# Graph convolution, adjacency-masked attention with projection, and layer normalisations per batch

A Trainium2 kernel in raw Bass, and a series of changes to it. Each change is traced through the code, then its result is given.

The kernel runs three blocks in which every engine has its own instruction stream, ordered only by counting semaphores. The first block loads the adjacency matrix and the weights, splits them into F32R high and low parts, and builds `mask_bias` from the zeros of `adj`. The second block loops over the batches: the PE multiplies by adjacency and `w0`, DVE, GpSimd and ACT normalise the rows into `u`, and the sync queue stores `u` and the two parts of its transpose in DRAM. The third block loads those parts, forms q, k and v, and runs 16 attention steps per batch through score banks, transpose banks and `probs`. Projection, two further normalisations and the store of the previous batch are interleaved with those steps, and most wait thresholds are a batch term plus a step term.

## The inputs

The reference program's inputs, by name, type and shape:

~~~text
x: float32 [32, 512, 512]
adj: float32 [512, 512]
L0_gnn_weight: float32 [512, 512]
L0_gnn_bias: float32 [512]
L1_gnn_w_qkv: float32 [512, 1536]
L1_gnn_w_proj: float32 [512, 512]
L1_gnn_b_proj: float32 [512]
L1_gnn_ln_gamma: float32 [512]
L1_gnn_ln_beta: float32 [512]
~~~

## The kernel

This version passes the check below.

~~~python
from contextlib import ExitStack
import concourse.bass as bass
from concourse import mybir
F32 = mybir.dt.float32
F32R = mybir.dt.float32r
BF16 = mybir.dt.bfloat16
ALU = mybir.AluOpType
ACT = mybir.ActivationFunctionType
P = 128
EPS = 1e-5
MASKED = -1.0e30
def graph_layers(nc, x, adj, w0, b0, wqkv, wproj, bproj, gamma, beta, out):
    B, N, D = x.shape
    T = N // P
    HEAD = 64
    PAIRS = D // (2 * HEAD)
    SCALE = float(HEAD) ** -0.5
    assert N == 512 and D == 512 and T == 4 and PAIRS == 4
    u_dram = nc.dram_tensor("u_rows", [B, N, D], F32, kind="Internal").ap()
    uth_dram = nc.dram_tensor("ut_hi", [B, P, T, N], F32, kind="Internal").ap()
    utl_dram = nc.dram_tensor("ut_lo", [B, P, T, N], F32, kind="Internal").ap()
    def rows(m):
        return m.rearrange("(t p) d -> p t d", p=P)
    def f32(ap):
        return ap.bitcast(F32)
    with ExitStack() as whole:
        def keep(name, shape, dt):
            return whole.enter_context(nc.sbuf_tensor(name, shape, dt))
        w_hi = keep("w_hi", [P, 4, T, D], F32R)
        w_lo = keep("w_lo", [P, 4, T, D], F32R)
        mask_bias = keep("mask_bias", [P, T, N], BF16)
        ident = keep("ident", [P, P], F32)
        half_neg = keep("half_neg", [P, 1], F32)
        bproj_row = keep("bproj_row", [P, D], F32)
        gamma_row = keep("gamma_row", [P, D], F32)
        beta_row = keep("beta_row", [P, D], F32)
        psum = [whole.enter_context(nc.psum_tensor(f"bank{i}", [P, 512], F32)) for i in range(8)]
        with ExitStack() as first:
            def sb(name, shape, dt):
                return first.enter_context(nc.sbuf_tensor(name, shape, dt))
            def sem(name):
                return first.enter_context(nc.semaphore(name))
            adjt_hi = sb("adjt_hi", [P, T, N], F32R)
            adjt_lo = sb("adjt_lo", [P, T, N], F32R)
            w0_hi = sb("w0_hi", [P, T, D], F32R)
            w0_lo = sb("w0_lo", [P, T, D], F32R)
            b0_row = sb("b0_row", [P, 1, D], F32)
            x_in = sb("x_in", [P, T, D], F32)
            xb = sb("xb", [P, T, D], F32)
            x_hi = sb("x_hi", [P, T, D], F32R)
            x_lo = sb("x_lo", [P, T, D], F32R)
            yt_hi = sb("yt_hi", [P, T, N], F32R)
            yt_lo = sb("yt_lo", [P, T, N], F32R)
            res = sb("res", [P, 2, D], F32)
            u = sb("u", [P, T, D], F32)
            ut_hi = sb("ut_hi_sb", [P, T, N], F32R)
            ut_lo = sb("ut_lo_sb", [P, T, N], F32R)
            stats = sb("stats", [P, T, 6], F32)
            mean_var = sb("mean_var", [P, T, 2], F32)
            var_eps = sb("var_eps", [P, T], F32)
            rstd = sb("rstd", [P, T], F32)
            shift = sb("shift", [P, T], F32)
            stage = [x_in, xb, u]
            ident_made = sem("ident_made")
            rows_in = sem("rows_in")
            chunk_in = [sem(f"chunk_in{i}") for i in range(3)]
            hi_made = sem("hi_made")
            lo_made = sem("lo_made")
            adj_turned = sem("adj_turned")
            adjt_hi_made = sem("adjt_hi_made")
            adjt_lo_made = sem("adjt_lo_made")
            mask_made = sem("mask_made")
            sources = [rows(adj), rows(w0)] + [rows(wqkv[:, i * D:(i + 1) * D]) for i in range(3)] + [rows(wproj)]
            parts = [None, (w0_hi[:], w0_lo[:])] + [(w_hi[:, i], w_lo[:, i]) for i in range(4)]
            with nc.Block() as block:
                @block.sync
                def _(sp):
                    for c in range(6):
                        if c == 3:
                            sp.wait_ge(adj_turned, T)
                            sp.wait_ge(mask_made, 1)
                        elif c > 3:
                            sp.wait_ge(lo_made, c - 3)
                        sp.dma_start(stage[c % 3][:], sources[c]).then_inc(chunk_in[c % 3], 16)
                    for row, src in ((b0_row[:, 0, :], b0), (bproj_row[:], bproj), (gamma_row[:], gamma),
                                     (beta_row[:], beta)):
                        sp.dma_start(row, src.partition_broadcast(P)).then_inc(rows_in, 16)
                    sp.wait_ge(rows_in, 64)
                @block.gpsimd
                def _(pool):
                    pool.memset(half_neg[:], -0.5)
                    pool.memset(ident[:], 0.0).then_inc(ident_made, 1)
                    pool.wait_ge(ident_made, 1)
                    pool.affine_select(out=ident[:], in_=ident[:], compare_op=ALU.not_equal, fill=1.0, base=0,
                                       pattern=[[-1, P]], channel_multiplier=1).then_inc(ident_made, 1)
                @block.tensor
                def _(pe):
                    pe.wait_ge(ident_made, 2)
                    pe.wait_ge(chunk_in[0], 16)
                    for m in range(T):
                        for n in range(T):
                            last = pe.transpose(psum[m][:, n * P:(n + 1) * P], stage[0][:, n, m * P:(m + 1) * P],
                                                ident[:])
                        last.then_inc(adj_turned, 1)
                @block.scalar
                def _(act):
                    for m in range(T):
                        act.wait_ge(adj_turned, m + 1)
                        act.activation(adjt_hi[:, m, :], psum[m][:], ACT.Copy).then_inc(adjt_hi_made, 1)
                    for c in range(1, 6):
                        act.wait_ge(chunk_in[c % 3], 16 * (c // 3 + 1))
                        act.activation(parts[c][0], stage[c % 3][:], ACT.Copy).then_inc(hi_made, 1)
                @block.vector
                def _(dve):
                    dve.wait_ge(chunk_in[0], 16)
                    dve.tensor_scalar(mask_bias[:], stage[0][:], 0.0, MASKED, ALU.is_equal, ALU.mult)\
                        .then_inc(mask_made, 1)
                    for m in range(T):
                        dve.wait_ge(adjt_hi_made, m + 1)
                        dve.tensor_tensor(adjt_lo[:, m, :], psum[m][:], f32(adjt_hi[:, m, :]), ALU.subtract)\
                            .then_inc(adjt_lo_made, 1)
                    for c in range(1, 6):
                        dve.wait_ge(hi_made, c)
                        dve.tensor_tensor(parts[c][1], stage[c % 3][:], f32(parts[c][0]), ALU.subtract)\
                            .then_inc(lo_made, 1)
            x_loaded = sem("x_loaded")
            xhi_made = sem("xhi_made")
            xlo_made = sem("xlo_made")
            xb_made = sem("xb_made")
            yz_done = sem("yz_done")
            yhi_made = sem("yhi_made")
            ylo_made = sem("ylo_made")
            res_made = sem("res_made")
            stats_made = sem("stats_made")
            mean_made = sem("mean_made")
            eps_added = sem("eps_added")
            rstd_made = sem("rstd_made")
            shift_made = sem("shift_made")
            u_made = sem("u_made")
            u_turned = sem("u_turned")
            uthi_made = sem("uthi_made")
            utlo_made = sem("utlo_made")
            u_stored = sem("u_stored")
            ut_stored = sem("ut_stored")
            yz_bank = psum[0:4]
            turn_bank = psum[4:6]
            with nc.Block() as block:
                @block.sync
                def _(sp):
                    def store_ut(b):
                        sp.wait_ge(utlo_made, b * 4 + 4)
                        sp.dma_start(uth_dram[b], f32(ut_hi[:])).then_inc(ut_stored, 16)
                        sp.dma_start(utl_dram[b], f32(ut_lo[:])).then_inc(ut_stored, 16)
                    def store_u(b):
                        sp.wait_ge(u_made, b * 4 + 4)
                        sp.dma_start(rows(u_dram[b]), u[:]).then_inc(u_stored, 16)
                    def load_x(b):
                        sp.wait_ge(xb_made, b)
                        sp.wait_ge(xlo_made, b)
                        sp.dma_start(x_in[:], rows(x[b])).then_inc(x_loaded, 16)
                    sp.dma_start(x_in[:], rows(x[0])).then_inc(x_loaded, 16)
                    load_x(1)
                    store_u(0)
                    with sp.Fori(1, B - 1, 1) as b:
                        load_x(b + 1)
                        store_ut(b - 1)
                        store_u(b)
                    store_ut(B - 2)
                    store_u(B - 1)
                    store_ut(B - 1)
                    sp.wait_ge(u_stored, 16 * B)
                    sp.wait_ge(ut_stored, 32 * B)
                @block.gpsimd
                def _(pool):
                    def batch(b, first=False):
                        pool.wait_ge(x_loaded, b * 16 + 16)
                        if not first:
                            pool.wait_ge(res_made, b * 4)
                        pool.tensor_tensor(xb[:], x_in[:], b0_row[:].to_broadcast((P, T, D)), ALU.add)\
                            .then_inc(xb_made, 1)
                        for j in range(T):
                            pool.wait_ge(eps_added, b * 4 + (j + 1))
                            pool.tensor_tensor(rstd[:, j:j + 1], var_eps[:, j:j + 1], half_neg[:], ALU.pow)\
                                .then_inc(rstd_made, 1)
                    batch(0, first=True)
                    with pool.Fori(1, B, 1) as b:
                        batch(b)
                @block.tensor
                def _(pe):
                    def y(b, j, first=False):
                        bank = yz_bank[j]
                        if j == 0:
                            pe.wait_ge(xlo_made, b + 1)
                        if not first:
                            pe.wait_ge(res_made, b * 4 + (j - 3))
                        n = 0
                        for a, c in ((x_hi, adjt_hi), (x_hi, adjt_lo), (x_lo, adjt_hi)):
                            for m in range(T):
                                last = pe.matmul(bank[:], a[:, m, j * P:(j + 1) * P], c[:, m, :],
                                                 start=n == 0, stop=n == 11)
                                n += 1
                        last.then_inc(yz_done, 1)
                    def z(b, j):
                        bank = yz_bank[j]
                        for m in range(T):
                            if j == 0:
                                pe.wait_ge(ylo_made, b * 4 + (m + 1))
                            for i, (a, c) in enumerate(((yt_hi, w0_hi), (yt_hi, w0_lo), (yt_lo, w0_hi))):
                                last = pe.matmul(bank[:], a[:, m, j * P:(j + 1) * P], c[:, m, :],
                                                 start=m == 0 and i == 0, stop=m == 3 and i == 2)
                        last.then_inc(yz_done, 1)
                    def turn(b, j, free=True):
                        pe.wait_ge(u_made, b * 4 + (j + 1))
                        if free:
                            pe.wait_ge(utlo_made, b * 4 + (j - 1))
                        for d in range(T):
                            last = pe.transpose(turn_bank[j % 2][:, d * P:(d + 1) * P], u[:, j, d * P:(d + 1) * P],
                                                ident[:])
                        last.then_inc(u_turned, 1)
                    def batch(b, first=False):
                        y(b, 0, first)
                        y(b, 1, first)
                        if not first:
                            turn(b - 1, 3)
                        y(b, 2, first)
                        y(b, 3, first)
                        z(b, 0)
                        z(b, 1)
                        turn(b, 0, free=not first)
                        z(b, 2)
                        turn(b, 1, free=not first)
                        z(b, 3)
                        turn(b, 2)
                    batch(0, first=True)
                    with pe.Fori(1, B, 1) as b:
                        batch(b)
                    turn(B - 1, 3)
                @block.scalar
                def _(act):
                    def x_hi_part(b):
                        act.wait_ge(x_loaded, b * 16 + 16)
                        act.activation(x_hi[:], x_in[:], ACT.Copy).then_inc(xhi_made, 1)
                    def y_hi_part(b, j):
                        act.wait_ge(yz_done, b * 8 + (j + 1))
                        act.activation(yt_hi[:, j, :], yz_bank[j][:], ACT.Copy).then_inc(yhi_made, 1)
                    def normalise(b, j):
                        act.wait_ge(shift_made, b * 4 + (j + 1))
                        act.activation(u[:, j, :], res[:, j % 2, :], ACT.Identity, bias=shift[:, j:j + 1],
                                       scale=rstd[:, j:j + 1]).then_inc(u_made, 1)
                    def ut_hi_part(b, j):
                        act.wait_ge(u_turned, b * 4 + (j + 1))
                        act.activation(ut_hi[:, :, j * P:(j + 1) * P],
                                       turn_bank[j % 2][:].rearrange("p (d n) -> p d n", d=T), ACT.Copy)\
                            .then_inc(uthi_made, 1)
                    def batch(b, first=False, last=False):
                        y_hi_part(b, 0)
                        y_hi_part(b, 1)
                        if not first:
                            ut_hi_part(b - 1, 3)
                        y_hi_part(b, 2)
                        y_hi_part(b, 3)
                        if not last:
                            x_hi_part(b + 1)
                        if not first:
                            act.wait_ge(u_stored, b * 16)
                            act.wait_ge(u_turned, b * 4)
                        normalise(b, 0)
                        normalise(b, 1)
                        if not first:
                            act.wait_ge(ut_stored, b * 32)
                        ut_hi_part(b, 0)
                        normalise(b, 2)
                        ut_hi_part(b, 1)
                        normalise(b, 3)
                        ut_hi_part(b, 2)
                    x_hi_part(0)
                    batch(0, first=True)
                    with act.Fori(1, B - 1, 1) as b:
                        batch(b)
                    batch(B - 1, last=True)
                    ut_hi_part(B - 1, 3)
                @block.vector
                def _(dve):
                    def x_lo_part(b):
                        dve.wait_ge(xhi_made, b + 1)
                        dve.tensor_tensor(x_lo[:], x_in[:], f32(x_hi[:]), ALU.subtract).then_inc(xlo_made, 1)
                    def y_lo_part(b, j):
                        dve.wait_ge(yhi_made, b * 4 + (j + 1))
                        dve.tensor_tensor(yt_lo[:, j, :], yz_bank[j][:], f32(yt_hi[:, j, :]), ALU.subtract)\
                            .then_inc(ylo_made, 1)
                    def row_stats(b, j, free=True):
                        dve.wait_ge(yz_done, b * 8 + (j + 5))
                        if j == 0:
                            dve.wait_ge(xb_made, b + 1)
                        if free:
                            dve.wait_ge(u_made, b * 4 + (j - 1))
                        dve.tensor_tensor(res[:, j % 2, :], yz_bank[j][:], xb[:, j, :], ALU.add)\
                            .then_inc(res_made, 1)
                        dve.wait_ge(res_made, b * 4 + (j + 1))
                        dve.bn_stats(stats[:, j, :], res[:, j % 2, :]).then_inc(stats_made, 1)
                        dve.wait_ge(stats_made, 1)
                        dve.wait_ge(stats_made, b * 4 + (j + 1))
                        dve.bn_aggr(mean_var[:, j, :], stats[:, j, :]).then_inc(mean_made, 1)
                        dve.wait_ge(mean_made, b * 4 + (j + 1))
                        dve.tensor_scalar(var_eps[:, j:j + 1], mean_var[:, j, 1:2], EPS, None, ALU.add)\
                            .then_inc(eps_added, 1)
                    def row_shift(b, j):
                        dve.wait_ge(rstd_made, b * 4 + (j + 1))
                        dve.tensor_scalar(shift[:, j:j + 1], mean_var[:, j, 0:1], rstd[:, j:j + 1], -1.0,
                                          ALU.mult, ALU.mult).then_inc(shift_made, 1)
                    def ut_lo_part(b, j):
                        dve.wait_ge(uthi_made, b * 4 + (j + 1))
                        cols = slice(j * P, (j + 1) * P)
                        dve.tensor_tensor(ut_lo[:, :, cols], turn_bank[j % 2][:].rearrange("p (d n) -> p d n", d=T),
                                          f32(ut_hi[:, :, cols]), ALU.subtract).then_inc(utlo_made, 1)
                    def batch(b, first=False, last=False):
                        y_lo_part(b, 0)
                        y_lo_part(b, 1)
                        if not first:
                            ut_lo_part(b - 1, 3)
                        y_lo_part(b, 2)
                        y_lo_part(b, 3)
                        if not last:
                            x_lo_part(b + 1)
                        for j in range(T):
                            row_stats(b, j, free=j >= 2 or not first)
                            row_shift(b, j)
                            if j > 0:
                                ut_lo_part(b, j - 1)
                    x_lo_part(0)
                    batch(0, first=True)
                    with dve.Fori(1, B - 1, 1) as b:
                        batch(b)
                    batch(B - 1, last=True)
                    ut_lo_part(B - 1, 3)
        with ExitStack() as second:
            def sb(name, shape, dt):
                return second.enter_context(nc.sbuf_tensor(name, shape, dt))
            def sem(name):
                return second.enter_context(nc.semaphore(name))
            xt_hi = sb("xt_hi", [P, T, N], F32R)
            xt_lo = sb("xt_lo", [P, T, N], F32R)
            q_hi = sb("q_hi", [P, PAIRS, N], F32R)
            q_lo = sb("q_lo", [P, PAIRS, N], F32R)
            k_hi = sb("k_hi", [P, PAIRS, N], F32R)
            k_lo = sb("k_lo", [P, PAIRS, N], F32R)
            v = sb("v", [P, T, 2 * PAIRS, 2, HEAD], F32R)
            probs = sb("probs", [P, 2, 2, N], F32)
            pt_hi = sb("pt_hi", [P, 2, T, N], F32R)
            pt_lo = sb("pt_lo", [P, 2, T, N], F32R)
            ot_hi = sb("ot_hi", [P, PAIRS, N], F32R)
            ot_lo = sb("ot_lo", [P, PAIRS, N], F32R)
            ot = sb("ot", [P, N], F32)
            o = sb("o", [P, T, D], F32)
            t = sb("t", [P, D], F32)
            bias_row = sb("bias_row", [P, 4, 2], F32)
            sums = sb("sums", [P, 4, 2], F32)
            inv_sums = sb("inv_sums", [P, 4, 2], F32)
            stats = sb("o_stats", [P, T, 2, 6], F32)
            mean_var = sb("o_mean_var", [P, T, 2, 2], F32)
            var_eps = sb("o_var_eps", [P, T, 2], F32)
            rstd = sb("o_rstd", [P, T, 2], F32)
            shift = sb("o_shift", [P, T, 2], F32)
            s_bank, t_bank, o_bank, g_bank = psum[0:2], psum[2:4], psum[4:6], psum[6:8]
            STEPS = PAIRS * T
            STRIP = 32
            scores_made = sem("scores_made")
            max_found = sem("max_found")
            exp_made = sem("exp_made")
            inv_made = sem("inv_made")
            probs_made = sem("probs_made")
            probs_turned = sem("probs_turned")
            pthi_made = sem("pthi_made")
            ptlo_made = sem("ptlo_made")
            pv_done = sem("pv_done")
            ot_half = sem("ot_half")
            ot_summed = sem("ot_summed")
            othi_made = sem("othi_made")
            otlo_made = sem("otlo_made")
            xt_loaded = sem("xt_loaded")
            qkv_done = sem("qkv_done")
            qkvhi_made = sem("qkvhi_made")
            qkvlo_made = sem("qkvlo_made")
            proj_done = sem("proj_done")
            o_made = sem("o_made")
            stats_made = [sem(f"o_stats_made{i}") for i in range(2)]
            mean_made = [sem(f"o_mean_made{i}") for i in range(2)]
            eps_added = [sem(f"o_eps_added{i}") for i in range(2)]
            rstd_made = [sem(f"o_rstd_made{i}") for i in range(2)]
            shift_made = [sem(f"o_shift_made{i}") for i in range(2)]
            ln_made = sem("ln_made")
            gamma_done = sem("gamma_done")
            beta_done = sem("beta_done")
            o_added = sem("o_added")
            u_loaded = sem("u_loaded")
            u_added = sem("u_added")
            y_made = sem("y_made")
            y_stored = sem("y_stored")
            QK = 2 * PAIRS
            unit_step = [4 + (12 * (i + 1) + 7) // 8 - 1 for i in range(QK)]
            ln_step = {2 + 3 * n: n for n in range(T)}
            with nc.Block() as block:
                @block.sync
                def _(sp):
                    def load_xt(b, first=False):
                        if not first:
                            sp.wait_ge(qkv_done, b * 12)
                        sp.dma_start(f32(xt_hi[:]), uth_dram[b]).then_inc(xt_loaded, 16)
                        sp.dma_start(f32(xt_lo[:]), utl_dram[b]).then_inc(xt_loaded, 16)
                    def finish(b):
                        for n in range(T):
                            sp.wait_ge(o_added, b * 4 + (n - 3))
                            sp.dma_start(o[:, n, :], u_dram[b - 1, n * P:(n + 1) * P, :]).then_inc(u_loaded, 16)
                            sp.wait_ge(y_made, b * 4 + (n - 3))
                            sp.dma_start(out[b - 1, n * P:(n + 1) * P, :], o[:, n, :]).then_inc(y_stored, 16)
                    load_xt(0, first=True)
                    load_xt(1)
                    with sp.Fori(1, B - 1, 1) as b:
                        load_xt(b + 1)
                        finish(b)
                    finish(B - 1)
                    finish(B)
                    sp.wait_ge(y_stored, 64 * B)
                @block.gpsimd
                def _(pool):
                    def normalise(b, k):
                        pool.wait_ge(inv_made, b * STEPS + (k + 1))
                        strip, rest = slice(0, STRIP), slice(STRIP, N)
                        pool.tensor_tensor(probs[:, k % 2, 0, strip], probs[:, k % 2, 0, strip],
                                           inv_sums[:, k % 4, 0:1].to_broadcast((P, STRIP)), ALU.mult)
                        for a, cols in ((0, rest), (1, slice(0, N))):
                            pool.tensor_scalar(probs[:, k % 2, a, cols], probs[:, k % 2, a, cols],
                                               inv_sums[:, k % 4, a:a + 1], 0.0, ALU.mult, ALU.add)\
                                .then_inc(probs_made, 1)
                    def power(b, n, i):
                        pool.wait_ge(eps_added[i], b * 4 + (n - 3))
                        pool.tensor_tensor(rstd[:, n, i:i + 1], var_eps[:, n, i:i + 1], half_neg[:], ALU.pow)\
                            .then_inc(rstd_made[i], 1)
                    def times_gamma(b, n):
                        pool.wait_ge(ln_made, b * 4 + (n - 3))
                        pool.tensor_tensor(t[:], t[:], gamma_row[:], ALU.mult).then_inc(gamma_done, 1)
                    def batch(b, attend=True, last_part=True, more=True):
                        for k in range(STEPS):
                            if attend and (k + 1 < STEPS or more):
                                normalise(b, k + 1)
                            if last_part:
                                if k < T:
                                    power(b, k, 0)
                                if k - 2 in ln_step:
                                    power(b, ln_step[k - 2], 1)
                                if k in ln_step:
                                    times_gamma(b, ln_step[k])
                    normalise(0, 0)
                    batch(0, last_part=False)
                    with pool.Fori(1, B - 1, 1) as b:
                        batch(b)
                    batch(B - 1, more=False)
                    batch(B, attend=False)
                @block.tensor
                def _(pe):
                    def scores(b, k):
                        pair, n = k // T % PAIRS, k % T
                        if n == 0:
                            pe.wait_ge(qkvlo_made, (b + k // STEPS) * 12 + (2 * pair + 2))
                        parts = ((q_hi, k_hi), (q_hi, k_lo), (q_lo, k_hi))
                        for a in range(2):
                            if not (isinstance(b, int) and b * STEPS + k == 0):
                                pe.wait_ge(max_found, b * 32 + (2 * k + a - 1))
                        for i, (l, r) in enumerate(parts):
                            for a in range(2):
                                h = slice(a * HEAD, (a + 1) * HEAD)
                                last = pe.matmul(s_bank[a][:], l[h, pair, n * P:(n + 1) * P], r[h, pair, :],
                                                 start=i == 0, stop=i == 2)
                                if i == 2:
                                    last.then_inc(scores_made, 1)
                    def turn(b, k):
                        for a in range(2):
                            pe.wait_ge(probs_made, b * 32 + (2 * k + a + 1))
                            if not (isinstance(b, int) and b * STEPS + k == 0):
                                pe.wait_ge(ptlo_made, b * 32 + (2 * k + a - 1))
                            for m in range(T):
                                last = pe.transpose(t_bank[a][:, m * P:(m + 1) * P],
                                                    probs[:, k % 2, a, m * P:(m + 1) * P], ident[:])
                            last.then_inc(probs_turned, 1)
                    def attend_v(b, p):
                        for a in range(2):
                            pe.wait_ge(ptlo_made, b * 32 + (8 * p + 7 + a))
                            if a == 0:
                                if p == 0:
                                    pe.wait_ge(qkvlo_made, b * 12 + 12)
                                if not (isinstance(b, int) and b * PAIRS + p == 0):
                                    pe.wait_ge(ot_summed, b * 8 + 2 * p)
                            for m in range(T):
                                w = v[:, m, 2 * p + a, :, :].rearrange("p s d -> p (s d)")
                                pe.matmul(o_bank[a][:], w, pt_hi[:, a, m, :], start=m == 0, stop=False)
                                last = pe.matmul(o_bank[a][:], w, pt_lo[:, a, m, :], start=False, stop=m == T - 1)
                            last.then_inc(pv_done, 1)
                    def qk_matmuls(b, first, count, begin=False):
                        for g in range(first, first + count):
                            i, (m, s) = g // 12, divmod(g % 12, 3)
                            if g == 0:
                                pe.wait_ge(xt_loaded, b * 32 + 32)
                            if g % 12 == 0:
                                if i >= 2:
                                    pe.wait_ge(qkvlo_made, b * 12 + (i - 1))
                                elif not begin and isinstance(b, int) and b == 1:
                                    pe.wait_ge(qkvlo_made, 11 + i)
                                elif not begin:
                                    pe.wait_ge(o_made, b * 4 + (i - 5))
                            pair, w = i // 2, i % 2
                            a, c = ((w_hi, xt_hi), (w_hi, xt_lo), (w_lo, xt_hi))[s]
                            last = pe.matmul(g_bank[i % 2][:], a[:, w, m, pair * P:(pair + 1) * P], c[:, m, :],
                                             start=g % 12 == 0, stop=g % 12 == 11)
                            if g % 12 == 11:
                                last.then_inc(qkv_done, 1)
                    def v_unit(b, n):
                        pe.wait_ge(qkvlo_made, b * 12 + (7 + n))
                        for m in range(T):
                            for s, (a, c) in enumerate(((xt_hi, w_hi), (xt_hi, w_lo), (xt_lo, w_hi))):
                                last = pe.matmul(g_bank[n % 2][:], a[:, m, n * P:(n + 1) * P], c[:, 2, m, :],
                                                 start=m == 0 and s == 0, stop=m == 3 and s == 2)
                        last.then_inc(qkv_done, 1)
                    def project(b, n):
                        if n < 2:
                            if isinstance(b, int) and b == B:
                                pe.wait_ge(o_made, 4 * (B - 1) + n - 1)
                            else:
                                pe.wait_ge(qkvlo_made, b * 12 + (11 + n))
                        else:
                            pe.wait_ge(o_made, b * 4 + (n - 5))
                        for p in range(PAIRS):
                            if n == 0 and p == PAIRS - 1:
                                pe.wait_ge(otlo_made, b * 4)
                            for s, (a, c) in enumerate(((ot_hi, w_hi), (ot_hi, w_lo), (ot_lo, w_hi))):
                                last = pe.matmul(g_bank[n % 2][:], a[:, p, n * P:(n + 1) * P], c[:, 3, p, :],
                                                 start=p == 0 and s == 0, stop=p == 3 and s == 2)
                        last.then_inc(proj_done, 1)
                    def batch(b, last_part=True, more=True):
                        for k in range(STEPS):
                            turn(b, k)
                            if k + 2 < STEPS or more:
                                scores(b, k + 2)
                            if k < T and last_part:
                                project(b, k)
                            if k >= T and more:
                                qk_matmuls(b + 1, 8 * (k - T), 8)
                            if k % T == T - 1:
                                attend_v(b, k // T)
                        if more:
                            for n in range(T):
                                v_unit(b + 1, n)
                    qk_matmuls(0, 0, 96, begin=True)
                    for n in range(T):
                        v_unit(0, n)
                    scores(0, 0)
                    scores(0, 1)
                    batch(0, last_part=False)
                    with pe.Fori(1, B - 1, 1) as b:
                        batch(b)
                    batch(B - 1, more=False)
                    for n in range(T):
                        project(B, n)
                @block.scalar
                def _(act):
                    def exponent(b, k):
                        for a in range(2):
                            act.wait_ge(max_found, b * 32 + (2 * k + a + 1))
                            act.activation(probs[:, k % 2, a, :], probs[:, k % 2, a, :], ACT.Exp,
                                           bias=bias_row[:, k % 4, a:a + 1], scale=-1.0,
                                           accum_out=sums[:, k % 4, a:a + 1]).then_inc(exp_made, 1)
                    def pt_hi_part(b, k):
                        n = k % T
                        for a in range(2):
                            act.wait_ge(probs_turned, b * 32 + (2 * k + a + 1))
                            act.activation(pt_hi[:, a, :, n * P:(n + 1) * P],
                                           t_bank[a][:].rearrange("p (m n) -> p m n", m=T), ACT.Copy)\
                                .then_inc(pthi_made, 1)
                    def qk_hi_part(b, i):
                        act.wait_ge(qkv_done, b * 12 + (i + 1))
                        act.activation((q_hi, k_hi)[i % 2][:, i // 2, :], g_bank[i % 2][:], ACT.Copy)\
                            .then_inc(qkvhi_made, 1)
                    def v_hi_part(b, n):
                        act.wait_ge(qkv_done, b * 12 + (n + 9))
                        act.activation(v[:, n, :, 0, :], g_bank[n % 2][:].rearrange("p (h d) -> p h d", d=HEAD),
                                       ACT.Copy).then_inc(qkvhi_made, 1)
                    def ot_parts(b, p):
                        act.wait_ge(pv_done, b * 8 + (2 * p + 1))
                        if not (isinstance(b, int) and b * PAIRS + p == 0):
                            act.wait_ge(otlo_made, b * 4 + p)
                        act.activation(ot[0:HEAD, :], o_bank[0][HEAD:P, :], ACT.Copy).then_inc(ot_half, 1)
                        act.wait_ge(pv_done, b * 8 + (2 * p + 2))
                        act.activation(ot[HEAD:P, :], o_bank[1][0:HEAD, :], ACT.Copy).then_inc(ot_half, 1)
                        act.wait_ge(ot_summed, b * 8 + (2 * p + 2))
                        act.activation(ot_hi[:, p, :], ot[:], ACT.Copy).then_inc(othi_made, 1)
                    def layernorm(b, n):
                        act.wait_ge(shift_made[0], b * 4 + (n - 3))
                        if not (isinstance(b, int) and b == 1 and n == 0):
                            act.wait_ge(y_made, b * 4 + (n - 4))
                        act.activation(t[:], o[:, n, :], ACT.Identity, bias=shift[:, n, 0:1],
                                       scale=rstd[:, n, 0:1]).then_inc(ln_made, 1)
                    def result(b, n):
                        act.wait_ge(shift_made[1], b * 4 + (n - 3))
                        act.activation(o[:, n, :], t[:], ACT.Identity, bias=shift[:, n, 1:2],
                                       scale=rstd[:, n, 1:2]).then_inc(y_made, 1)
                    def batch(b, attend=True, last_part=True, more=True):
                        for k in range(STEPS):
                            if attend:
                                pt_hi_part(b, k)
                                if k + 2 < STEPS or more:
                                    exponent(b, k + 2)
                            if last_part:
                                if k - 3 in ln_step:
                                    result(b, ln_step[k - 3])
                                if k in ln_step:
                                    layernorm(b, ln_step[k])
                            if attend and more and k in unit_step:
                                qk_hi_part(b + 1, unit_step.index(k))
                            if attend and k % T == 0 and k > 0:
                                ot_parts(b, k // T - 1)
                        if attend:
                            ot_parts(b, PAIRS - 1)
                        if attend and more:
                            for n in range(T):
                                v_hi_part(b + 1, n)
                    for i in range(QK):
                        qk_hi_part(0, i)
                    for n in range(T):
                        v_hi_part(0, n)
                    exponent(0, 0)
                    exponent(0, 1)
                    batch(0, last_part=False)
                    batch(1)
                    with act.Fori(2, B - 1, 1) as b:
                        batch(b)
                    batch(B - 1, more=False)
                    batch(B, attend=False)
                @block.vector
                def _(dve):
                    def masked_max(b, k, waited=False):
                        if not waited:
                            dve.wait_ge(scores_made, b * 32 + (2 * k + 2))
                        for a in range(2):
                            dve.tensor_tensor_reduce(probs[:, k % 2, a, :], s_bank[a][:], mask_bias[:, k % T, :],
                                                     -SCALE, 3.0e38, ALU.add, ALU.min,
                                                     bias_row[:, k % 4, a:a + 1]).then_inc(max_found, 1)
                    def inverse(b, k):
                        dve.wait_ge(exp_made, b * 32 + (2 * k + 2))
                        dve.reciprocal(inv_sums[:, k % 4, :], sums[:, k % 4, :]).then_inc(inv_made, 1)
                    def pt_lo_part(b, k, scores_too):
                        cols = slice(k % T * P, (k % T + 1) * P)
                        for a in range(2):
                            dve.wait_ge(pthi_made, b * 32 + (2 * k + a + 1))
                            if a == 1 and scores_too:
                                dve.wait_ge(scores_made, b * 32 + (2 * k + 6))
                            dve.tensor_tensor(pt_lo[:, a, :, cols], t_bank[a][:].rearrange("p (m n) -> p m n", m=T),
                                              f32(pt_hi[:, a, :, cols]), ALU.subtract).then_inc(ptlo_made, 1)
                    def qk_lo_part(b, i):
                        dve.wait_ge(qkvhi_made, b * 12 + (i + 1))
                        hi, lo = ((q_hi, q_lo), (k_hi, k_lo))[i % 2]
                        dve.tensor_tensor(lo[:, i // 2, :], g_bank[i % 2][:], f32(hi[:, i // 2, :]), ALU.subtract)\
                            .then_inc(qkvlo_made, 1)
                    def v_lo_part(b, n):
                        dve.wait_ge(qkvhi_made, b * 12 + (n + 9))
                        dve.tensor_tensor(v[:, n, :, 1, :], g_bank[n % 2][:].rearrange("p (h d) -> p h d", d=HEAD),
                                          f32(v[:, n, :, 0, :]), ALU.subtract).then_inc(qkvlo_made, 1)
                    def ot_parts(b, p):
                        for a in range(2):
                            dve.wait_ge(ot_half, b * 8 + (2 * p + a + 1))
                            h = slice(a * HEAD, (a + 1) * HEAD)
                            dve.tensor_tensor(ot[h, :], o_bank[a][h, :], ot[h, :], ALU.add).then_inc(ot_summed, 1)
                        dve.wait_ge(othi_made, b * 4 + (p + 1))
                        dve.tensor_tensor(ot_lo[:, p, :], ot[:], f32(ot_hi[:, p, :]), ALU.subtract)\
                            .then_inc(otlo_made, 1)
                    def statistics(b, n, i, rows_of):
                        dve.bn_stats(stats[:, n, i, :], rows_of).then_inc(stats_made[i], 1)
                        dve.wait_ge(stats_made[i], 1)
                        dve.wait_ge(stats_made[i], b * 4 + (n - 3))
                        dve.bn_aggr(mean_var[:, n, i, :], stats[:, n, i, :]).then_inc(mean_made[i], 1)
                        dve.wait_ge(mean_made[i], b * 4 + (n - 3))
                        dve.tensor_scalar(var_eps[:, n, i:i + 1], mean_var[:, n, i, 1:2], EPS, None, ALU.add)\
                            .then_inc(eps_added[i], 1)
                    def row_shift(b, n, i):
                        dve.wait_ge(rstd_made[i], b * 4 + (n - 3))
                        dve.tensor_scalar(shift[:, n, i:i + 1], mean_var[:, n, i, 0:1], rstd[:, n, i:i + 1], -1.0,
                                          ALU.mult, ALU.mult).then_inc(shift_made[i], 1)
                    def add_bproj(b, n):
                        dve.wait_ge(proj_done, b * 4 + (n - 3))
                        if not (isinstance(b, int) and b == 1):
                            dve.wait_ge(y_stored, b * 64 + 16 * (n - 7))
                        dve.tensor_tensor(o[:, n, :], g_bank[n % 2][:], bproj_row[:], ALU.add).then_inc(o_made, 1)
                        dve.wait_ge(o_made, b * 4 + (n - 3))
                        statistics(b, n, 0, o[:, n, :])
                    def add_beta_o(b, n):
                        dve.wait_ge(gamma_done, b * 4 + (n - 3))
                        dve.tensor_tensor(t[:], t[:], beta_row[:], ALU.add).then_inc(beta_done, 1)
                        dve.wait_ge(beta_done, b * 4 + (n - 3))
                        dve.tensor_tensor(t[:], t[:], o[:, n, :], ALU.add).then_inc(o_added, 1)
                    def add_u(b, n):
                        dve.wait_ge(o_added, b * 4 + (n - 3))
                        dve.wait_ge(u_loaded, b * 64 + 16 * (n - 3))
                        dve.tensor_tensor(t[:], t[:], o[:, n, :], ALU.add).then_inc(u_added, 1)
                        dve.wait_ge(u_added, b * 4 + (n - 3))
                        statistics(b, n, 1, t[:])
                    def batch(b, attend=True, last_part=True, more=True):
                        for k in range(STEPS):
                            if last_part:
                                if 1 <= k <= T:
                                    row_shift(b, k - 1, 0)
                                if k - 3 in ln_step:
                                    row_shift(b, ln_step[k - 3], 1)
                            if attend:
                                if k + 1 < STEPS or more:
                                    inverse(b, k + 1)
                                ahead = k + 2 < STEPS or more
                                pt_lo_part(b, k, ahead)
                                if ahead:
                                    masked_max(b, k + 2, waited=True)
                            if last_part:
                                if k < T:
                                    add_bproj(b, k)
                                if k - 1 in ln_step:
                                    add_beta_o(b, ln_step[k - 1])
                                if k - 2 in ln_step:
                                    add_u(b, ln_step[k - 2])
                            if attend and more and k in unit_step:
                                qk_lo_part(b + 1, unit_step.index(k))
                            if attend and k % T == 0 and k > 0:
                                ot_parts(b, k // T - 1)
                        if attend:
                            ot_parts(b, PAIRS - 1)
                        if attend and more:
                            for n in range(T):
                                v_lo_part(b + 1, n)
                    for i in range(QK):
                        qk_lo_part(0, i)
                    for n in range(T):
                        v_lo_part(0, n)
                    masked_max(0, 0)
                    masked_max(0, 1)
                    inverse(0, 0)
                    batch(0, last_part=False)
                    batch(1)
                    with dve.Fori(2, B - 1, 1) as b:
                        batch(b)
                    batch(B - 1, more=False)
                    batch(B, attend=False)
_INS = ["x", "adj", "L0_gnn_weight", "L0_gnn_bias", "L1_gnn_w_qkv", "L1_gnn_w_proj", "L1_gnn_b_proj",
        "L1_gnn_ln_gamma", "L1_gnn_ln_beta"]
def kernel(**inputs):
    import numpy as _np
    import concourse.bacc as _bacc
    from concourse import mybir as _mybir
    from concourse.bass_utils import run_bass_kernel_spmd as _run
    nc = _bacc.Bacc("TRN2", target_bir_lowering=False, num_devices=1)
    arrays, args = {}, []
    for name in _INS:
        a = _np.ascontiguousarray(inputs[name])
        arrays[f"in_{name}_dram"] = a
        args.append(nc.dram_tensor(f"in_{name}_dram", a.shape, _mybir.dt.from_np(a.dtype), kind="ExternalInput").ap())
    shape = arrays["in_x_dram"].shape
    out = nc.dram_tensor("out_0_dram", shape, _mybir.dt.float32, kind="ExternalOutput").ap()
    graph_layers(nc, *args, out)
    r = _run(nc, [arrays], core_ids=[0])
    return r.results[0]["out_0_dram"]
~~~

## The check

Each version is built for the chip and then run in the instruction-level simulator with its race detector on. The run must end, and the outputs must be finite and agree with the reference within bounds. A version can fail by a data race (a PSUM bank conflict among them), a semaphore race, a deadlock, NaN or inf, wrong values, a read of memory that it has not written, or a refusal by the build. The simulator fills memory that was never written with NaN and refuses most reads of bytes that still belong to an earlier tile.

## Change 1, to the kernel above

~~~diff
--- before.py
+++ after.py
@@ -298,8 +298,8 @@
                             .then_inc(res_made, 1)
                         dve.wait_ge(res_made, b * 4 + (j + 1))
                         dve.bn_stats(stats[:, j, :], res[:, j % 2, :]).then_inc(stats_made, 1)
+                        dve.wait_ge(stats_made, b * 4 + (j + 1))
                         dve.wait_ge(stats_made, 1)
-                        dve.wait_ge(stats_made, b * 4 + (j + 1))
                         dve.bn_aggr(mean_var[:, j, :], stats[:, j, :]).then_inc(mean_made, 1)
                         dve.wait_ge(mean_made, b * 4 + (j + 1))
                         dve.tensor_scalar(var_eps[:, j:j + 1], mean_var[:, j, 1:2], EPS, None, ALU.add)\
@@ -363,7 +363,6 @@
             shift = sb("o_shift", [P, T, 2], F32)
             s_bank, t_bank, o_bank, g_bank = psum[0:2], psum[2:4], psum[4:6], psum[6:8]
             STEPS = PAIRS * T
-            STRIP = 32
             scores_made = sem("scores_made")
             max_found = sem("max_found")
             exp_made = sem("exp_made")
@@ -425,11 +424,9 @@
                 def _(pool):
                     def normalise(b, k):
                         pool.wait_ge(inv_made, b * STEPS + (k + 1))
-                        strip, rest = slice(0, STRIP), slice(STRIP, N)
-                        pool.tensor_tensor(probs[:, k % 2, 0, strip], probs[:, k % 2, 0, strip],
-                                           inv_sums[:, k % 4, 0:1].to_broadcast((P, STRIP)), ALU.mult)
-                        for a, cols in ((0, rest), (1, slice(0, N))):
-                            pool.tensor_scalar(probs[:, k % 2, a, cols], probs[:, k % 2, a, cols],
+                        pool.wait_ge(inv_made, 1)
+                        for a in range(2):
+                            pool.tensor_scalar(probs[:, k % 2, a, :], probs[:, k % 2, a, :],
                                                inv_sums[:, k % 4, a:a + 1], 0.0, ALU.mult, ALU.add)\
                                 .then_inc(probs_made, 1)
                     def power(b, n, i):
@@ -636,22 +633,19 @@
                     batch(B, attend=False)
                 @block.vector
                 def _(dve):
-                    def masked_max(b, k, waited=False):
-                        if not waited:
-                            dve.wait_ge(scores_made, b * 32 + (2 * k + 2))
-                        for a in range(2):
+                    def masked_max(b, k):
+                        for a in range(2):
+                            dve.wait_ge(scores_made, b * 32 + (2 * k + a + 1))
                             dve.tensor_tensor_reduce(probs[:, k % 2, a, :], s_bank[a][:], mask_bias[:, k % T, :],
                                                      -SCALE, 3.0e38, ALU.add, ALU.min,
                                                      bias_row[:, k % 4, a:a + 1]).then_inc(max_found, 1)
                     def inverse(b, k):
                         dve.wait_ge(exp_made, b * 32 + (2 * k + 2))
                         dve.reciprocal(inv_sums[:, k % 4, :], sums[:, k % 4, :]).then_inc(inv_made, 1)
-                    def pt_lo_part(b, k, scores_too):
+                    def pt_lo_part(b, k):
                         cols = slice(k % T * P, (k % T + 1) * P)
                         for a in range(2):
                             dve.wait_ge(pthi_made, b * 32 + (2 * k + a + 1))
-                            if a == 1 and scores_too:
-                                dve.wait_ge(scores_made, b * 32 + (2 * k + 6))
                             dve.tensor_tensor(pt_lo[:, a, :, cols], t_bank[a][:].rearrange("p (m n) -> p m n", m=T),
                                               f32(pt_hi[:, a, :, cols]), ALU.subtract).then_inc(ptlo_made, 1)
                     def qk_lo_part(b, i):
@@ -673,8 +667,8 @@
                             .then_inc(otlo_made, 1)
                     def statistics(b, n, i, rows_of):
                         dve.bn_stats(stats[:, n, i, :], rows_of).then_inc(stats_made[i], 1)
+                        dve.wait_ge(stats_made[i], b * 4 + (n - 3))
                         dve.wait_ge(stats_made[i], 1)
-                        dve.wait_ge(stats_made[i], b * 4 + (n - 3))
                         dve.bn_aggr(mean_var[:, n, i, :], stats[:, n, i, :]).then_inc(mean_made[i], 1)
                         dve.wait_ge(mean_made[i], b * 4 + (n - 3))
                         dve.tensor_scalar(var_eps[:, n, i:i + 1], mean_var[:, n, i, 1:2], EPS, None, ALU.add)\
@@ -711,10 +705,9 @@
                             if attend:
                                 if k + 1 < STEPS or more:
                                     inverse(b, k + 1)
-                                ahead = k + 2 < STEPS or more
-                                pt_lo_part(b, k, ahead)
-                                if ahead:
-                                    masked_max(b, k + 2, waited=True)
+                                pt_lo_part(b, k)
+                                if k + 2 < STEPS or more:
+                                    masked_max(b, k + 2)
                             if last_part:
                                 if k < T:
                                     add_bproj(b, k)
~~~

The change reorders two waits after `bn_stats`, makes `normalise` scale each whole half of `probs` with one `tensor_scalar` after a further `inv_made` wait, and moves the `scores_made` wait from `pt_lo_part` into each half of `masked_max`. Two things are to be checked: whether `masked_max` touches `s_bank[a]` and `probs` only after the PE has finished with them, and whether each `probs_made` increment covers its whole half.

In `scores(b, k)` the loop over `i` is outside the loop over `a`, and the `i == 2` matmul of each half increments `scores_made`. Two increments per step make 32 per batch, so half `a` brings the count to `b * 32 + (2 * k + a + 1)`, the value `masked_max` awaits. Matmuls complete in program order: at 2k+1 bank `s_bank[0]` is finished, and the one matmul left writes `s_bank[1]`. The next step's matmuls wait for `max_found` at 2k+1 and 2k+2, so neither bank is rewritten early. For `probs`, `pt_lo_part(b, k)` awaits `pthi_made` 2k+2, and ACT reaches that only after `probs_turned` 2k+2. The transposes of `turn(b, k)` have therefore read `probs[:, k % 2]` before `masked_max(b, k + 2)` writes it.

Each `tensor_scalar` in `normalise` spans `probs[:, k % 2, a, :]`, all 512 columns, and carries one increment, which `turn` awaits as `b * 32 + (2 * k + a + 1)`. The added `inv_made` wait and the constant `stats_made` waits that moved down demand 1, which the counted thresholds already include.

Verdict: it passes the check.

Result: the version passed the check.

## Change 2, on top of change 1

~~~diff
--- before.py
+++ after.py
@@ -8,7 +8,6 @@
 ACT = mybir.ActivationFunctionType
 P = 128
 EPS = 1e-5
-MASKED = -1.0e30
 def graph_layers(nc, x, adj, w0, b0, wqkv, wproj, bproj, gamma, beta, out):
     B, N, D = x.shape
     T = N // P
@@ -69,6 +68,7 @@
             adj_turned = sem("adj_turned")
             adjt_hi_made = sem("adjt_hi_made")
             adjt_lo_made = sem("adjt_lo_made")
+            zero_found = sem("zero_found")
             mask_made = sem("mask_made")
             sources = [rows(adj), rows(w0)] + [rows(wqkv[:, i * D:(i + 1) * D]) for i in range(3)] + [rows(wproj)]
             parts = [None, (w0_hi[:], w0_lo[:])] + [(w_hi[:, i], w_lo[:, i]) for i in range(4)]
@@ -78,7 +78,7 @@
                     for c in range(6):
                         if c == 3:
                             sp.wait_ge(adj_turned, T)
-                            sp.wait_ge(mask_made, 1)
+                            sp.wait_ge(zero_found, 1)
                         elif c > 3:
                             sp.wait_ge(lo_made, c - 3)
                         sp.dma_start(stage[c % 3][:], sources[c]).then_inc(chunk_in[c % 3], 16)
@@ -113,8 +113,10 @@
                 @block.vector
                 def _(dve):
                     dve.wait_ge(chunk_in[0], 16)
-                    dve.tensor_scalar(mask_bias[:], stage[0][:], 0.0, MASKED, ALU.is_equal, ALU.mult)\
-                        .then_inc(mask_made, 1)
+                    dve.tensor_scalar(mask_bias[:], stage[0][:], 0.0, -3.0e38, ALU.is_equal, ALU.mult)\
+                        .then_inc(zero_found, 1)
+                    dve.wait_ge(zero_found, 1)
+                    dve.tensor_scalar(mask_bias[:], mask_bias[:], 10.0, None, ALU.mult).then_inc(mask_made, 1)
                     for m in range(T):
                         dve.wait_ge(adjt_hi_made, m + 1)
                         dve.tensor_tensor(adjt_lo[:, m, :], psum[m][:], f32(adjt_hi[:, m, :]), ALU.subtract)\
@@ -299,7 +301,6 @@
                         dve.wait_ge(res_made, b * 4 + (j + 1))
                         dve.bn_stats(stats[:, j, :], res[:, j % 2, :]).then_inc(stats_made, 1)
                         dve.wait_ge(stats_made, b * 4 + (j + 1))
-                        dve.wait_ge(stats_made, 1)
                         dve.bn_aggr(mean_var[:, j, :], stats[:, j, :]).then_inc(mean_made, 1)
                         dve.wait_ge(mean_made, b * 4 + (j + 1))
                         dve.tensor_scalar(var_eps[:, j:j + 1], mean_var[:, j, 1:2], EPS, None, ALU.add)\
@@ -424,7 +425,6 @@
                 def _(pool):
                     def normalise(b, k):
                         pool.wait_ge(inv_made, b * STEPS + (k + 1))
-                        pool.wait_ge(inv_made, 1)
                         for a in range(2):
                             pool.tensor_scalar(probs[:, k % 2, a, :], probs[:, k % 2, a, :],
                                                inv_sums[:, k % 4, a:a + 1], 0.0, ALU.mult, ALU.add)\
@@ -668,7 +668,6 @@
                     def statistics(b, n, i, rows_of):
                         dve.bn_stats(stats[:, n, i, :], rows_of).then_inc(stats_made[i], 1)
                         dve.wait_ge(stats_made[i], b * 4 + (n - 3))
-                        dve.wait_ge(stats_made[i], 1)
                         dve.bn_aggr(mean_var[:, n, i, :], stats[:, n, i, :]).then_inc(mean_made[i], 1)
                         dve.wait_ge(mean_made[i], b * 4 + (n - 3))
                         dve.tensor_scalar(var_eps[:, n, i:i + 1], mean_var[:, n, i, 1:2], EPS, None, ALU.add)\
~~~

The change builds `mask_bias` in two multiplications, by -3.0e38 and then by 10.0, lets the sync queue wait on the new `zero_found`, and drops the constant waits on `stats_made` and `inv_made`. Two things are to be checked: whether the masked values give finite results through `masked_max`, `exponent` and `normalise`, and whether every access to `mask_bias` is ordered after the write it depends on.

The first `tensor_scalar` writes -3.0e38 where `adj` is zero, and zero elsewhere; BF16 reaches about 3.39e38, so this value is finite. The second multiplies by 10.0 in fp32. The product, -3.0e39, lies beyond fp32's 3.4e38, so every masked element of `mask_bias` is stored as -inf. `masked_max(0, 0)` then reads `mask_bias[:, 0, :]` as an operand, and its output to `probs` is -inf times `-SCALE`, which is +inf. The seed `3.0e38` bounds only `bias_row`.

On a chip a row with at least one edge would still come out right, because its minimum is finite and `ACT.Exp` maps -inf to 0. A row without an edge would sum to 0 and multiply 0 by an infinite inverse.

`dve.wait_ge(zero_found, 1)` separates the two writes, and the sync queue needs only the first, the one reading `stage[0]`. `masked_max` follows on the same strict FIFO queue, behind waits on later DVE work such as `res_made`. The order holds, but the kernel computes with infinite data, which the check rejects.

Verdict: it produces NaN or inf.

Result: the version produced NaN or inf.

~~~text
NonfiniteError: mask_bias has 63394 nonfinite elements, 96.7315673828125%
~~~

## Change 3, to the kernel above

~~~diff
--- before.py
+++ after.py
@@ -650,8 +650,6 @@
                         cols = slice(k % T * P, (k % T + 1) * P)
                         for a in range(2):
                             dve.wait_ge(pthi_made, b * 32 + (2 * k + a + 1))
-                            if a == 1 and scores_too:
-                                dve.wait_ge(scores_made, b * 32 + (2 * k + 6))
                             dve.tensor_tensor(pt_lo[:, a, :, cols], t_bank[a][:].rearrange("p (m n) -> p m n", m=T),
                                               f32(pt_hi[:, a, :, cols]), ALU.subtract).then_inc(ptlo_made, 1)
                     def qk_lo_part(b, i):
~~~

The change removes from `pt_lo_part` the wait on `scores_made` that preceded its second subtraction, and leaves `masked_max(b, k + 2, waited=True)` as it was. Two things are to be checked: whether `masked_max` reads `s_bank` only after the matmuls of `scores(b, k + 2)` have finished, and whether it overwrites `probs[:, k % 2]` only after the transposes of `turn(b, k)` have read it.

At k = 0 the PE runs `turn(0, 0)` and then the six matmuls of `scores(0, 2)`, three into each of `psum[0]` and `psum[1]`, whose last two raise `scores_made` to 5 and 6. Their own waits need `max_found` 3 and 4, which `masked_max(0, 1)` has supplied. DVE's earlier waits on `scores_made` reached only 2 and 4. In `pt_lo_part(0, 0)` it awaits `pthi_made` 1 and 2; through ACT's wait on `probs_turned` these reach back to the last transpose of `turn(0, 0)` and to no matmul after it.

`masked_max(0, 2, waited=True)` skips its own wait, so DVE reads `s_bank[0]` while the third matmul into that bank can still be writing. By the Trainium skill, "PSUM — Partial Sum Buffer", two engines on one bank and quadrant collide without arbitration, and the read returns wrong data; even without overlap it could see a partial sum.

The overwrite of `probs[:, 0]` is ordered: `pthi_made` 2 implies `probs_turned` 2, after both halves were transposed. The first unordered access is the read of bank 0.

Verdict: it fails with a data race.

Result: the version failed with a data race.

~~~text
PsumBankConflict: PSUM bank conflict (core 0): DVE READ(bank0) and the earlier PE WRITE(bank0) both use PSUM bank 0, partitions 0-31, and nothing orders them: the earlier instruction is PE instruction #3769 and engine DVE is only synchronized with PE instructions through #3764. Two engines may not access one 2048-byte PSUM bank within the same 32-partition quadrant at the same time, reads included and whether or not their bytes overlap (here partitions 0-127 on PE and 0-127 on DVE): the bank is one single-ported RAM per partition and the hardware does not arbitrate. On trn2 the NEFF runs to completion and NRT reports TRAINIUM_NC_ERROR_TYPE_PSUM_COLLISION (NRT_EXEC_COMPLETED_WITH_ERR, code 1004), a colliding read can return corrupted data and a colliding Activation or DVE write is mostly dropped; measured for every pairing of a PE write, an Activation read or write and a DVE read or write in one block, clean across quadrants and across banks. Order the two with a semaphore wait, or put them on different banks. (neuron-cc's scheduler fences such pairs, in a pass concourse does not run; Tile serializes the accesses to each PSUM bank.)
[cut]
~~~

## Change 4, on top of change 1

~~~diff
--- before.py
+++ after.py
@@ -17,8 +17,8 @@
     SCALE = float(HEAD) ** -0.5
     assert N == 512 and D == 512 and T == 4 and PAIRS == 4
     u_dram = nc.dram_tensor("u_rows", [B, N, D], F32, kind="Internal").ap()
-    uth_dram = nc.dram_tensor("ut_hi", [B, P, T, N], F32, kind="Internal").ap()
-    utl_dram = nc.dram_tensor("ut_lo", [B, P, T, N], F32, kind="Internal").ap()
+    uth_dram = nc.dram_tensor("ut_hi", [B, P, T, N], F32R, kind="Internal").ap()
+    utl_dram = nc.dram_tensor("ut_lo", [B, P, T, N], F32R, kind="Internal").ap()
     def rows(m):
         return m.rearrange("(t p) d -> p t d", p=P)
     def f32(ap):
@@ -69,6 +69,7 @@
             adj_turned = sem("adj_turned")
             adjt_hi_made = sem("adjt_hi_made")
             adjt_lo_made = sem("adjt_lo_made")
+            zero_found = sem("zero_found")
             mask_made = sem("mask_made")
             sources = [rows(adj), rows(w0)] + [rows(wqkv[:, i * D:(i + 1) * D]) for i in range(3)] + [rows(wproj)]
             parts = [None, (w0_hi[:], w0_lo[:])] + [(w_hi[:, i], w_lo[:, i]) for i in range(4)]
~~~

The change declares the DRAM tensors behind `uth_dram` and `utl_dram` as F32R instead of F32, and allocates a semaphore `zero_found` that no instruction uses. Two things are to be checked: whether the sync queue can carry the stores in `store_ut` from the `f32` views into those tensors, and whether it can carry the loads in `load_xt` from those tensors into `f32` views.

`store_ut` issues `sp.dma_start(uth_dram[b], f32(ut_hi[:]))`. The helper `f32` bitcasts the source to F32, while the DRAM tensor behind `uth_dram` is now declared F32R. The two access patterns carry different dtypes, and a float32r destination counts as a cast whatever the source. A casting transfer must be issued from GpSimd, a rule applied at build time, and this one is on the sync queue. Equal element sizes of 4 bytes do not exempt it. In the second block the sync stream traces `load_x(1)` and `store_u(0)` first, which involve neither tensor; `store_ut(b - 1)` inside `sp.Fori(1, B - 1, 1)` is the first line to name one, so the build stops there, at `uth_dram`.

The loads in `load_xt` have the reverse mismatch: source `uth_dram[b]` is F32R and destination `f32(xt_hi[:])` is F32, again on the sync queue. They stand in the third block and are traced after the store, so they are not reached. The unused `zero_found` adds no instruction and no wait.

Verdict: the build refuses it.

Result: the version was refused by the build.

~~~text
ValueError: only gpsimd can initiate dmas that cast (dtypes that differ, or float32r to float32r), but attempted to cast in_=AP(tensor=SBTensorHandle(name='ut_hi_sb', shape=VecI64([128, 4, 512]), dtype=dt.float32, base_partition=0, manual_sbuf_range=None, manual_base_name=None, donated_from=None), offset=0, ap=[[2048, 128], [512, 4], [1, 512]], const_val=None, runtime_checks=(), dep_tracking_offset=None) to out=AP(tensor=DRamTensorHandle(name='ut_hi', shape=VecI64([32, 128, 4, 512]), dtype=dt.float32r, base_partition=0, manual_sbuf_range=None, manual_base_name=None, donated_from=None), offset=RuntimeValue(val=BinaryOp(left=RuntimeValue(val=BinaryOp(left=RuntimeValue(val=RegisterHandles(handles=(RegisterHandle(name="SP_SP___fori_162_i_snap_165", engine=SP),)), min_val=1, max_val=30, guaranteed_mod_val=0, out_of_modulus=1), right=RuntimeValue(val=-1, min_val=-1, max_val=-1, guaranteed_mod_val=0, out_of_modulus=-1), op=add), min_val=0, max_val=29, guaranteed_mod_val=0, out_of_modulus=1), right=RuntimeValue(val=262144, min_val=262144, max_val=262144, guaranteed_mod_val=0, out_of_modulus=262144), op=mult), min_val=0, max_val=7602176, guaranteed_mod_val=0, out_of_modulus=262144), ap=[[2048, 128], [512, 4], [1, 512]], const_val=None, runtime_checks=(), dep_tracking_offset=None)
[cut]
~~~

## Change 5, to the kernel above

~~~diff
--- before.py
+++ after.py
@@ -149,8 +149,8 @@
                 def _(sp):
                     def store_ut(b):
                         sp.wait_ge(utlo_made, b * 4 + 4)
-                        sp.dma_start(uth_dram[b], f32(ut_hi[:])).then_inc(ut_stored, 16)
-                        sp.dma_start(utl_dram[b], f32(ut_lo[:])).then_inc(ut_stored, 16)
+                        sp.dma_start(uth_dram[b], ut_hi[:]).then_inc(ut_stored, 16)
+                        sp.dma_start(utl_dram[b], ut_lo[:]).then_inc(ut_stored, 16)
                     def store_u(b):
                         sp.wait_ge(u_made, b * 4 + 4)
                         sp.dma_start(rows(u_dram[b]), u[:]).then_inc(u_stored, 16)
~~~

The change passes `ut_hi` and `ut_lo` to the two stores in `store_ut` as F32R tiles, without the `f32` view, while `uth_dram` and `utl_dram` stay F32. Two things are to be checked: whether the sync queue can carry a transfer with that source and destination dtype, and whether `load_xt` later reads from `uth_dram` and `utl_dram` the same values that `ut_hi` and `ut_lo` held.

`ut_hi` and `ut_lo` are allocated as `[P, T, N], F32R`, and the DRAM tensors behind `uth_dram` and `utl_dram` are declared F32. With `ut_hi[:]` passed directly, the store's source carries F32R and its destination F32. The Trainium skill, "DMA: Bandwidth & Descriptors", names a transfer whose source dtype differs from its destination dtype a cast, and allows it only from GpSimd, checked when the kernel is built. `store_ut` uses `sp.dma_start`, so the sync queue is asked to cast. Both types hold 4 bytes, but the rule compares the dtypes of the two access patterns. The first trace of the function is `store_ut(b - 1)` in `sp.Fori(1, B - 1, 1)`, and its `ut_hi` line precedes the `ut_lo` line with the same mismatch.

`load_xt` copies F32 DRAM into `f32(xt_hi[:])`, a plain transfer. It follows `sp.wait_ge(ut_stored, 32 * B)` on the same queue, and two stores of 16 per batch give that count. A float32r source is read as float32, so the values would match, but the build ends at the store.

Verdict: the build refuses it.

Result: the version was refused by the build.

~~~text
ValueError: only gpsimd can initiate dmas that cast (dtypes that differ, or float32r to float32r), but attempted to cast in_=AP(tensor=SBTensorHandle(name='ut_hi_sb', shape=VecI64([128, 4, 512]), dtype=dt.float32r, base_partition=0, manual_sbuf_range=None, manual_base_name=None, donated_from=None), offset=0, ap=[[2048, 128], [512, 4], [1, 512]], const_val=None, runtime_checks=(), dep_tracking_offset=None) to out=AP(tensor=DRamTensorHandle(name='ut_hi', shape=VecI64([32, 128, 4, 512]), dtype=dt.float32, base_partition=0, manual_sbuf_range=None, manual_base_name=None, donated_from=None), offset=RuntimeValue(val=BinaryOp(left=RuntimeValue(val=BinaryOp(left=RuntimeValue(val=RegisterHandles(handles=(RegisterHandle(name="SP_SP___fori_162_i_snap_165", engine=SP),)), min_val=1, max_val=30, guaranteed_mod_val=0, out_of_modulus=1), right=RuntimeValue(val=-1, min_val=-1, max_val=-1, guaranteed_mod_val=0, out_of_modulus=-1), op=add), min_val=0, max_val=29, guaranteed_mod_val=0, out_of_modulus=1), right=RuntimeValue(val=262144, min_val=262144, max_val=262144, guaranteed_mod_val=0, out_of_modulus=262144), op=mult), min_val=0, max_val=7602176, guaranteed_mod_val=0, out_of_modulus=262144), ap=[[2048, 128], [512, 4], [1, 512]], const_val=None, runtime_checks=(), dep_tracking_offset=None)
[cut]
~~~
